# A change to a kernel

A Trainium2 kernel in raw Bass. Each change is traced through the code before it is run; then its result is given, and at the end why.

## The inputs

From the reference program:

~~~python
kernel_name = 'mk_recurrent_d2_jaxref_r8_03f8a8'
~~~

The reference program's inputs, by name, type and shape:

~~~text
L0_attn_x: float32 [8, 512, 128]
L0_attn_Wz: float32 [128, 128]
L0_attn_bz: float32 [128]
L0_attn_Wx: float32 [128, 128]
L0_attn_bx: float32 [128]
L0_attn_WB: float32 [128, 16]
L0_attn_bB: float32 [16]
L0_attn_WC: float32 [128, 16]
L0_attn_bC: float32 [16]
L0_attn_Wdt: float32 [128, 128]
L0_attn_bdt: float32 [128]
L0_attn_A_log: float32 [128, 16]
L0_attn_Wout: float32 [128, 128]
L0_attn_bout: float32 [128]
L0_ffn_router_w: float32 [8, 128]
L0_ffn_w1_w: float32 [8, 512, 128]
L0_ffn_w1_b: float32 [8, 512]
L0_ffn_w2_w: float32 [8, 128, 512]
L0_ffn_w2_b: float32 [8, 128]
L0_ffn_wg_w: float32 [8, 512, 128]
L0_ffn_wg_b: float32 [8, 512]
L1_attn_WQ: float32 [128, 128]
L1_attn_WK: float32 [128, 128]
L1_attn_WV: float32 [128, 128]
L1_ffn_w_ln1: float32 [128]
L1_ffn_Wq: float32 [128, 1024]
L1_ffn_Wkva: float32 [128, 48]
L1_ffn_Wkvb: float32 [16, 512]
L1_ffn_Wo: float32 [1024, 128]
L1_ffn_w_ln2: float32 [128]
L1_ffn_Wgate: float32 [128, 8]
L1_ffn_expert_bias: float32 [8]
L1_ffn_Wg: float32 [8, 128, 64]
L1_ffn_Wu: float32 [8, 128, 64]
L1_ffn_Wd: float32 [8, 64, 128]
L1_ffn_sWg: float32 [1, 128, 64]
L1_ffn_sWu: float32 [1, 128, 64]
L1_ffn_sWd: float32 [1, 64, 128]
~~~

## The kernel

This version passes the check below. Parts that the changes do not touch are left out, as marked.

~~~python
from contextlib import ExitStack
import numpy as np
import concourse.bass as bass
from concourse import mybir
ALU = mybir.AluOpType
ACT = mybir.ActivationFunctionType
AX = mybir.AxisListType.X
F32 = mybir.dt.float32
BF16 = mybir.dt.bfloat16
F32R = mybir.dt.float32r
U32 = mybir.dt.uint32
P = 128
B, L = 8, 512
J = L // P
NS = 16
E, FF = 8, 512
# ... lines 17 to 21 left out
MT = E * I1 // P
# ... lines 23 to 38 left out
    ("before", [P, P]), ("ones", [P, P]), ("steps", [P, T]), ("tiles", [P, NT]),
# ... lines 40 to 46 left out
LAYER0_ONLY = {"before", "ones", "steps", "tiles", "router0"}
# ... lines 48 to 51 left out
COUNTS = ("before", "ones", "steps", "tiles")
# ... lines 53 to 57 left out
def two_layers(nc, x, w, out, xs, ys):
    with ExitStack() as ctx:
        def sb(name, shape, dt=F32):
            return ctx.enter_context(nc.sbuf_tensor(name, shape, dt))
        def sems(names, scope=ctx):
            return [scope.enter_context(nc.semaphore(n)) for n in names.split()]
# ... lines 64 to 70 left out
        bank = [ctx.enter_context(nc.psum_tensor(f"bank{i}", [P, 2, L], F32)) for i in range(4)]
        def bk(i):
            return bank[i // 2][:, i % 2, :]
# ... lines 74 to 118 left out
    def link(ins):
        count[0] += 1
        ins.then_inc(sem, 1)
        eng.wait_ge(sem, count[0])
# ... lines 123 to 129 left out
def scan_tiles(nc, ctx):
    def sb(name, shape, dt=F32):
        return ctx.enter_context(nc.sbuf_tensor("sc_" + name, shape, dt))
# ... lines 133 to 139 left out
class Scan:
# ... lines 141 to 173 left out
        af, v, s, c = self.nc.scalar.activation, self.v, self.s, self.c
# ... lines 175 to 189 left out
    def decay(self, act, b, k):
# ... lines 191 to 195 left out
        for j in range(PER):
            state = PER * k + j
            last = self.nc.scalar.activation(self.v["a"][:, n % 2, j, 1:L], self.v["dt"][:, 1:L], ACT.Exp,
                                             scale=self.neg_a[:, state:state + 1])
# ... lines 200 to 246 left out
        to = v["ub"] if k >= 1 else v["y"]
# ... lines 248 to 266 left out
def route(nc, sems_of_stage, bk, c, x, xs, t):
# ... lines 268 to 271 left out
    with ExitStack() as own:
        def sb(name, shape, dt=F32):
            return own.enter_context(nc.sbuf_tensor(name, shape, dt))
# ... lines 275 to 289 left out
        slot = sb("slot", [P, T, E])
# ... lines 291 to 312 left out
        with nc.Block() as block:
            @block.sync
            def _(sp):
# ... lines 316 to 332 left out
                late = 0
# ... lines 334 to 372 left out
            def _(pe):
                mm = nc.tensor.matmul
# ... lines 375 to 381 left out
                            last = nc.tensor.transpose(bk(b % 4)[:, j * P:(j + 1) * P], rows_all[:, b * J + j, :], c["ident"][:])
# ... lines 383 to 471 left out
            def _(pool):
                link = chain_of(pool, s["pool_chain"])
                g_ = nc.gpsimd
# ... lines 475 to 609 left out
def experts0(nc, sems_of_stage, bk, c, xs, ys, t):
# ... lines 611 to 613 left out
    with ExitStack() as own:
        def sb(name, shape, dt=F32):
            return own.enter_context(nc.sbuf_tensor(name, shape, dt))
# ... lines 617 to 639 left out
        with nc.Block() as block:
            @block.sync
            def _(sp):
# ... lines 643 to 652 left out
                for m in range(NT):
                    w, half = divmod(m, 2)
# ... lines 655 to 665 left out
            def _(pe):
                mm = nc.tensor.matmul
# ... lines 668 to 673 left out
                        last = nc.tensor.transpose(bk(4)[:, i * P:(i + 1) * P], xrow[:, 2 * w + i, :], c["ident"][:])
# ... lines 675 to 737 left out
            def _(act):
# ... lines 739 to 767 left out
                def late(m):
                    at = chunk_due(m)
                    return m >= 2 and at is not None and at[1] % 2 == 0
# ... lines 771 to 844 left out
def top_two(v, dve, link, t, s, turn):
    prob, small, gates, rank, cmp_a, cmp_b, c = (t[k] for k in "prob small gates rank cmp_a cmp_b c".split())
# ... lines 847 to 861 left out
    v.tensor_tensor(gates[:], gates[:], over(2), ALU.mult).then_inc(s["gates_ready"], 1)
SLOTS = 24
WHEN = dict(
# ... lines 865 to 867 left out
    heads_a=27, heads_b=30, squares=31, roots2=31, scale2=32, turn2=33, router=35, rank=38, gates_a=38, gates_b=39, ups_a=39, ups_b=40, ups_c=41,
# ... lines 869 to 879 left out
LAST_SLOT = SLOTS * B - 1
RING = 3
HEADS_KEPT = 5
ROWS_KEPT = 3
DENS, INVERT, SPREAD, TAKE = 7, 8, 8, 11
def layer1(nc, sems_of_stage, bk, bank, c, x, ys, out, t):
# ... lines 886 to 889 left out
    with ExitStack() as own:
        def sb(name, shape, dt=F32):
            return own.enter_context(nc.sbuf_tensor(name, shape, dt))
        xt = sb("xt", [P, 3, J, P])
        xn = sb("xn", [P, ROWS_KEPT, J, P])
# ... lines 895 to 897 left out
        mean_sq, rrms2, ssq = sb("mean_sq", [P, J]), sb("rrms2", [P, J]), sb("ssq", [P, J])
        expert_out = sb("expert_out", [P, 2, J, P])
        grow0 = sb("grow0", [P, J, P])
        xr = grow0
        prob, small = sb("prob", [P, J, E]), sb("small", [P, J, 4])
        rank, gates = sb("rank", [P, J, E]), sb("gates", [P, J, E])
        srow = sb("srow", [P, 2, J, P])
        kk = sb("kk", [P, 2, L])
# ... lines 906 to 909 left out
        q_kind = sb("q_kind", [P, 3, L])
        neg_max = sb("neg_max", [P, 2, 4, J])
        turned_rows = sb("turned_rows", [32 + J * E, 2, P])
        neg_max_t, gates_t = turned_rows[0:4 * J, :, :], kk[32:32 + E, 0, :]
        gates_rows = turned_rows[32:32 + J * E, 0, :]
        probs = sb("probs", [P, RING, 2, L])
        o = sb("o", [P, HEADS_KEPT, L])
        dens, recs, rec_wide = sb("dens", [P, 16]), sb("recs", [P, 16]), sb("rec_wide", [P, L])
        work_a, work_b = sb("work_a", [P, L]), sb("work_b", [P, L])
# ... lines 919 to 921 left out
        x2 = sb("x2", [P, J, P])
        hm = sb("hm", [P, MT + 1, L])
# ... lines 924 to 926 left out
        xm, xm_t, ffn = work_a, work_b, work_a
        def rows_of(tile):
            return tile[:].rearrange("p (j d) -> p j d", j=J)
        names = ("x_in moe0_ready tanh0_ready grow_ready var_ready rstd_ready rrms_ready xn_ready xnt_psum xnt_ready xr_ready xrt_psum xrt_ready "
                 "xts_in k_psum k_used kk_ready kr_ready rope_psum rope_used rope_ready lat_psum lat_ready vaug_psum vaug_ready "
                 "qk1_psum qk1_ready v1_psum v1_ready s1_psum max1_ready p1_ready pt_psum pt_ready rden1_ready av1_psum srow_ready "
                 "wide_psum den_psum den_ready rec_psum max_psum max_used nmt_psum nmt_ready st_psum p_ready av_done o_ready dens_in recip_ready rec_out rec_in yn_ready "
                 "att_psum x2_ready ssq_ready rrms2_ready xm_ready xmt_psum xmt_ready logits_psum logits_used shifted exp_ready gates_ready "
                 "gates_psum gates_t_ready gates_out gates_in g1_psum silu1_ready u1_psum hm1_ready hm_ready moe_psum moe_ready tanh_ready "
                 "out_ready stored dve_chain pool_chain moe0_parts tanh0_parts grow_parts")
        s = dict(zip(names.split(), sems_of_stage(" ".join("l1_" + n for n in names.split()), own, taken)))
        max_in = sems_of_stage("l1_max_in0 l1_max_in1", own, taken)
        q_in = sems_of_stage("l1_q_in0 l1_q_in1", own, taken)
        rows_gathered = t["rows_gathered"]
        first_rows = sems_of_stage(" ".join(f"l1_first_rows{j}" for j in range(J)), own, taken)
        key_groups = (((0, 0),), ((1, 0), (3, 3 * P)), ((2, 0),))
        KG = len(key_groups)
        query_groups = (((3, 0),), ((2, 0), (0, 3 * P)), ((1, 0),))
# ... lines 945 to 953 stand in the diff
                eng.wait_ge(s["rope_ready"], 2 * m + kind + 1)
# ... lines 955 to 972 left out
        def quad_due(slot, after):
            quad, rest = divmod(slot - after, 6)
            return quad if rest == 0 and 0 <= quad < 4 * B else None
        QUADS, SLOT0, SLOT1 = 4 * B, -SLOTS - 6, SLOTS * B + SLOTS + 2
        with nc.Block() as block:
            @block.sync
            def _(sp):
# ... lines 980 to 1024 left out
                for slot in range(SLOT0, SLOT1):
# ... lines 1026 to 1045 left out
                    if slot == WHEN["latents0"]:
# ... lines 1047 to 1049 left out
                        spread_gates(b)
                    if (at := scan_due(slot, "fetch")) is not None:
# ... lines 1052 to 1058 stand in the diff
            def _(pe):
                mm = nc.tensor.matmul
                tr = nc.tensor.transpose
                ident = c["ident"]
                held = {}
                def claim(n, taker, count):
                    if n in held:
                        pe.wait_ge(*held[n])
                    held[n] = (taker, count)
                    return bk(n)
                def keep_clock(to, n):
                    for _ in range(n):
                        mm(to[:, 0:L], t["ident16"][:], t["mask16"][:].unsqueeze(1).to_broadcast([P, J, P]), start=True, stop=True)
                def scores(slot):
# ... lines 1073 to 1079 left out
                    if slot >= 1:
                        pe.wait_ge(s["p_ready"], slot)
# ... lines 1082 to 1138 left out
                def rows_to_t(to, rows, sem):
                    for j in range(J):
                        last = tr(to[:, j * P:(j + 1) * P], rows[:, j, :], ident[:])
                    last.then_inc(s[sem], 1)
# ... lines 1143 to 1153 left out
                def gate_part(b, n, to):
                    mm(claim(to, s["silu1_ready"], (MT + 1) * b + n + 1), c["wg1"][:, n * P:(n + 1) * P], xm_t[:],
                       start=True, stop=True).then_inc(s["g1_psum"], 1)
                def up_part(b, n, to):
                    mm(claim(to, s["hm1_ready"], (MT + 1) * b + n + 1), c["wu1"][:, n * P:(n + 1) * P], xm_t[:],
                       start=True, stop=True).then_inc(s["u1_psum"], 1)
                def down_part(b, j, to):
                    for n in range(MT + 1):
                        last = mm(to[:, j * P:(j + 1) * P], hm[:, n, j * P:(j + 1) * P], c["wd1"][:, n * P:(n + 1) * P],
                                  start=(n == 0), stop=(n == MT))
                    return last
                def heads_part(to, b, g, j):
                    return mm(to[:, j * P:(j + 1) * P], o[:, (4 * b + g) % HEADS_KEPT, j * P:(j + 1) * P], wvo[:, g, :],
                              start=(g == 0 and j == 0), stop=(g == 3 and j == J - 1))
                def last_reciprocals():
                    turned_dens = claim(6, s["den_ready"], 1)
                    wide = claim(7, s["yn_ready"], QUADS)
                    rows = o[:, (QUADS - 1) % HEADS_KEPT, :]
                    pe.wait_ge(s["o_ready"], QUADS)
# ... lines 1173 to 1186 stand in the diff
                    if 0 <= slot < SLOTS * B:
                        scores(slot)
                    if 0 <= quad < QUADS:
                        maxima(quad, j)
                    if 0 <= slot < SLOTS * B:
# ... lines 1192 to 1204 left out
                    if (at := scan_due(slot, "z")) is not None:
                        scan.project("z", claim(at[1], scan.s["sc_z"], at[0] + 1), xn_ts[:])
                    if (at := scan_due(slot, "bc")) is not None:
                        pe.wait_ge(s["xts_in"], 16 * (at[0] - SCANNED + 1))
                        scan.project("bc", claim(at[1], scan.s["sc_bc"], at[0] + 1), xn_ts[:])
                    if (at := scan_due(slot, "dt")) is not None:
# ... lines 1211 to 1223 stand in the diff
                        last.then_inc(s["att_psum"], 1)
                    if (b := due(slot, "turn_xn")) is not None:
                        to = claim(7, s["xnt_ready"], b + 1)
                        if b == 0:
                            keep_clock(to, 34)
                        pe.wait_ge(s["xn_ready"], b + 1)
                        rows_to_t(to, xn[:, b % ROWS_KEPT, :, :], "xnt_psum")
                    if (b := due(slot, "turn_xr")) is not None:
                        pe.wait_ge(s["xr_ready"], b + 1)
                        rows_to_t(claim(6, s["xrt_ready"], b + 1), xr, "xrt_psum")
                    if (b := due(slot, "turn2")) is not None:
                        to = claim(7, s["xmt_ready"], b + 1)
# ... lines 1236 to 1242 stand in the diff
                        pe.wait_ge(s["xrt_ready"], b + 1)
                        mm(claim(5, s["k_used"], b + 1), wk_kind[:, 0, :], xr_t[:], start=True, stop=True)
                        mm(claim(6, s["k_used"], b + 1), wk_kind[:, 1, :], xr_t[:], start=True, stop=True).then_inc(s["k_psum"], 1)
                    if (b := due(slot, "router")) is not None:
                        pe.wait_ge(s["xmt_ready"], b + 1)
                        to = claim(7, s["logits_used"], b + 1)
# ... lines 1249 to 1259 left out
                    if (b := due(slot, "values")) is not None:
                        if b == 0:
                            keep_clock(bk(3), 7)
                        to = claim(5, s["vaug_ready"], b + 1)
# ... lines 1264 to 1298 stand in the diff
                        to = claim(6, s["gates_t_ready"], b + 1)
                        tr(to[0:J * E, 0:P], gates[:].rearrange("p j e -> p (j e)"), ident[:]).then_inc(s["gates_psum"], 1)
                    if (b := due(slot, "qk1")) is not None:
                        pe.wait_ge(s["xnt_ready"], b + 1)
                        mm(claim(5, s["qk1_ready"], 2 * b + 1), c["wq1"][:], xn_t[:], start=True, stop=True).then_inc(s["qk1_psum"], 1)
                        mm(claim(6, s["qk1_ready"], 2 * b + 2), c["wk1"][:], xn_t[:], start=True, stop=True).then_inc(s["qk1_psum"], 1)
# ... lines 1305 to 1326 left out
                    if (b := due(slot, "average1")) is not None:
                        pe.wait_ge(s["pt_ready"], 3 * b + 3)
                        pe.wait_ge(s["v1_ready"], b + 1)
                        to = claim(5, s["srow_ready"], b + 1)
                        for i in range(J):
                            for kt in range(i + 1):
                                gk, col = {0: (0, 0), 1: (1, 0), 3: (1, 3 * P), 2: (2, 0)}[kt]
# ... lines 1334 to 1347 stand in the diff
                    if slot == LAST_SLOT:
                        to = claim(5, s["moe_ready"], B - 1)
                        pe.wait_ge(s["hm_ready"], B - 1)
                        down_part(B - 2, 0, to)
            @block.scalar
            def _(act):
                af = nc.scalar.activation
                def exponentials(slot):
# ... lines 1356 to 1361 left out
                    af(probs[:, slot % RING, :, 0:width], bank[1][:, :, 0:width], ACT.Exp, scale=0.125).then_inc(s["p_ready"], 1)
                def take_quad(quad):
                    act.wait_ge(s["av_done"], KG * (quad + 1))
                    if quad >= HEADS_KEPT:
                        act.wait_ge(s["att_psum"], (quad - HEADS_KEPT) // 4 + 1)
                    af(o[:, quad % HEADS_KEPT, :], bk(4), ACT.Copy).then_inc(s["o_ready"], 1)
                def take_maxima(quad):
# ... lines 1369 to 1371 left out
                    af(neg_max_t[:, quad % 2, :], bk(7)[0:4 * J, 0:P], ACT.Copy).then_inc(s["nmt_ready"], 1)
# ... lines 1373 to 1380 left out
                def silus(b, first, last_n, banks):
                    for n, at in zip(range(first, last_n), banks):
                        act.wait_ge(s["g1_psum"], (MT + 1) * b + n + 1)
                        if n == 0 and b >= 1:
                            act.wait_ge(s["moe_psum"], b)
                        af(hm[:, n, :], bk(at), ACT.Silu).then_inc(s["silu1_ready"], 1)
                for slot in range(SLOT0, SLOT1):
# ... lines 1388 to 1403 left out
                    if due(slot, "silu0") == 0:
                        for j in range(J):
                            act.wait_ge(s["moe0_parts"], j + 1)
                            af(grow0[:, j, :], expert_out[:, 0, j, :], ACT.Tanh, scale=0.5).then_inc(s["tanh0_parts"], 1)
# ... lines 1408 to 1417 stand in the diff
                        af(xn_t[:], bk(7), ACT.Copy).then_inc(s["xnt_ready"], 1)
                    if (b := due(slot, "turn_xr")) is not None:
                        act.wait_ge(s["xrt_psum"], b + 1)
                        af(xr_t[:], bk(6), ACT.Copy, scale=c["ln1"][:]).then_inc(s["xrt_ready"], 1)
                    if (b := due(slot, "turn2")) is not None:
                        act.wait_ge(s["xmt_psum"], b + 1)
                        act.wait_ge(s["ssq_ready"], b + 1)
                        af(xm_t[:], bk(7), ACT.Copy, scale=c["ln2"][:]).then_inc(s["xmt_ready"], 1)
# ... lines 1426 to 1428 left out
                    if (b := due(slot, "key")) is not None:
                        act.wait_ge(s["kk_ready"], b + 1)
                        af(kr[:, b % 2, :], kk[:, b % 2, :], ACT.Copy).then_inc(s["kr_ready"], 1)
                    if (b := due(slot, "latents0")) is not None:
                        latents(b, 0)
                    if slot == WHEN["latents0"]:
                        query_rows(act, 0, 0, 1)
                    if (b := due(slot, "latents1")) is not None:
                        latents(b, 1)
# ... lines 1438 to 1451 stand in the diff
                            act.wait_ge(s["gates_out"], 16 * b)
                        af(gates_rows, bk(6)[0:J * E, 0:P], ACT.Copy).then_inc(s["gates_t_ready"], 1)
                    if (b := due(slot, "qk1")) is not None:
                        for n, to in ((0, q1), (1, k1)):
                            act.wait_ge(s["qk1_psum"], 2 * b + n + 1)
                            af(to[:], bk(5 + n), ACT.Copy, scale=(float(P) ** -0.5 if n == 0 else 1.0)).then_inc(s["qk1_ready"], 1)
                        act.wait_ge(s["v1_psum"], b + 1)
                        af(v1[:].rearrange("p j d -> p (j d)"), bk(7), ACT.Copy).then_inc(s["v1_ready"], 1)
                    if (b := due(slot, "scores1")) is not None:
                        act.wait_ge(s["max1_ready"], b + 1)
                        act.wait_ge(q_in[1], 96 * (b + 1))
                        for g in range(KG):
                            for i, at in query_groups[g]:
                                n = (i + 1) * P
                                last = af(p1[:, g, at:at + n], bk(5 + g)[:, at:at + n], ACT.Exp, bias=neg_max1[:, i:i + 1],
                                          accum_out=den1[:, i:i + 1])
                            last.then_inc(s["p1_ready"], 1)
                    if (b := due(slot, "turn1")) is not None:
                        if b >= 2:
                            act.wait_ge(s["hm_ready"], b - 1)
                        for g in range(KG):
                            width = sum(L - kt * P for kt, _ in key_groups[g])
                            act.wait_ge(s["pt_psum"], 3 * b + g + 1)
# ... lines 1475 to 1481 stand in the diff
                g_ = nc.gpsimd
                for slot in range(SLOT0, SLOT1):
                    if slot == SCAN_START - 7:
                        for k in range(2):
                            for what in range(2):
                                scan.load_rows(pool, SCANNED, k, what)
                    for what, ahead in ((0, 7), (1, 5)):
                        if (at := chunk_due(slot, -ahead)) is not None and at > (SCANNED, 1):
                            if at == (SCANNED, 2) and what == 0:
                                pool.wait_ge(q_in[0], 96)
                            scan.load_rows(pool, *at, what)
                    if (b := due(slot, "gather")) is not None:
                        if b == 1:
                            pool.wait_ge(s["grow_parts"], J)
# ... lines 1496 to 1503 left out
                    if (b := due(slot, "roots")) is not None:
                        pool.wait_ge(s["var_ready"], b + 1)
                        link(g_.tensor_scalar(spread2[:], mv[:, :, 1], EPS, None, ALU.add))
                        g_.tensor_tensor(rstd[:], spread2[:], t["minus_half"][:], ALU.pow).then_inc(s["rstd_ready"], 1)
# ... lines 1508 to 1511 left out
                        g_.tensor_tensor(rrms[:], spread2[:], t["minus_half"][:], ALU.pow).then_inc(s["rrms_ready"], 1)
# ... lines 1513 to 1517 left out
            def _(dve):
# ... lines 1519 to 1527 left out
                    v.scalar_tensor_tensor(grow0[:, j, :], grow0[:, j, :], 1.0, expert_out[:, 0, j, :], ALU.add, ALU.mult).then_inc(s["grow_parts"], 1)
# ... lines 1529 to 1534 left out
                def reduce_maxima(quad, j):
# ... lines 1536 to 1542 left out
                    last.then_inc(s["max_used"], 1)
                def rope(b, tile):
# ... lines 1545 to 1556 left out
                    v.tensor_tensor(q_kind[:, 1, :], bk(5), sin_q[:], ALU.mult)
                    v.tensor_tensor(turned[:, 1, :], bk(6), cos_q[:], ALU.mult).then_inc(s["rope_used"], 1)
# ... lines 1559 to 1564 stand in the diff
                    v.tensor_tensor(hm[:, n, :], bk(at), hm[:, n, :], ALU.mult).then_inc(s["hm1_ready"], 1)
                scan.finish(dve, SCANNED - 1, bk(2))
                for slot in range(SLOT0, SLOT1):
                    quad, j = divmod(slot + LEAD, 6)
                    if 0 <= quad < QUADS:
# ... lines 1570 to 1582 left out
                    if (at := scan_due(slot, "gate")) is not None:
                        scan.gate(dve, at[0])
# ... lines 1585 to 1593 stand in the diff
                        dve.wait_ge(s["x_in"], 16)
                        for j in range(J):
# ... lines 1596 to 1613 left out
                    if (b := due(slot, "end0")) is not None and b >= 1:
                        dve.wait_ge(s["tanh0_ready"], b)
                        v.scalar_tensor_tensor(grow0[:], grow0[:], 1.0, expert_out[:, 0, :, :], ALU.add, ALU.mult).then_inc(s["grow_ready"], 1)
                        dve.wait_ge(s["grow_ready"], b)
                        dve.wait_ge(scan.s["sc_rows"], b + 1)
                        link(v.scalar_tensor_tensor(grow0[:], t["scan"]["rows"][:, b % 3, :, :], 0.5, grow0[:], ALU.mult, ALU.mult))
                        dve.wait_ge(s["x_in"], 16 * (b + 1))
                        link(v.tensor_tensor(xt[:, b % 3, :, :], xt[:, b % 3, :, :], grow0[:], ALU.add))
                        for j in range(J):
                            last = v.bn_stats(stats[:, j, :], xt[:, b % 3, j, :])
                        link(last)
# ... lines 1625 to 1633 stand in the diff
                            dve.wait_ge(s["x2_ready"], b - ROWS_KEPT + 1)
                        for j in range(J):
                            last = v.tensor_scalar(xn[:, b % ROWS_KEPT, j, :], xt[:, b % 3, j, :], mv[:, j, 0:1], rstd[:, j:j + 1],
                                                   ALU.subtract, ALU.mult)
                        last.then_inc(s["xn_ready"], 1)
                    if (b := due(slot, "scale")) is not None:
                        dve.wait_ge(s["xn_ready"], b + 1)
                        dve.wait_ge(s["rrms_ready"], b + 1)
                        v.tensor_tensor(xr[:], xn[:, b % ROWS_KEPT, :, :], rrms[:].unsqueeze(2).to_broadcast([P, J, P]), ALU.mult).then_inc(s["xr_ready"], 1)
# ... lines 1643 to 1651 stand in the diff
                            dve.wait_ge(s["rope_ready"], 4 * b)
                        v.tensor_tensor(kk[:, b % 2, :], bk(5), cos_k[:], ALU.mult)
                        v.scalar_tensor_tensor(turned[:, 0, :], bk(6), c["one_row"][:], sin_k[:], ALU.add, ALU.mult).then_inc(s["k_used"], 1)
                        dve.wait_ge(s["k_used"], b + 1)
                        v.tensor_tensor(kk[:, b % 2, :], kk[:, b % 2, :], turned[:, 0, :], ALU.add).then_inc(s["kk_ready"], 1)
                    if (b := due(slot, "router")) is not None:
                        dve.wait_ge(s["logits_psum"], b + 1)
                        v.tensor_tensor(prob[:], bk(7).rearrange("p (j e) -> p j e", j=J)[:, :, 0:E],
                                        c["bias1"][:].unsqueeze(1).to_broadcast([P, J, E]), ALU.add).then_inc(s["logits_used"], 1)
# ... lines 1661 to 1666 left out
                    if (b := due(slot, "rank")) is not None:
                        if b >= 1:
# ... lines 1669 to 1681 stand in the diff
                            dve.wait_ge(s["s1_psum"], 3 * b + g + 1)
# ... lines 1683 to 1694 stand in the diff
                        v.tensor_tensor(hm[:, 0:MT, :], hm[:, 0:MT, :], gate_wide[:], ALU.mult).then_inc(s["hm_ready"], 1)
# ... lines 1696 to 1699 left out
                    if (b := due(slot, "turn1")) is not None:
                        dve.wait_ge(s["p1_ready"], 3 * b + 3)
# ... lines 1702 to 1712 stand in the diff
                        dve.wait_ge(s["rden1_ready"], b + 1)
                        if b >= 2:
                            dve.wait_ge(s["out_ready"], b - 1)
                        v.tensor_tensor(srow[:, b % 2, :, :], bk(5).rearrange("p (j d) -> p j d", j=J),
                                        rden1[:].unsqueeze(2).to_broadcast([P, J, P]), ALU.mult).then_inc(s["srow_ready"], 1)
                    if (quad := quad_due(slot, INVERT)) is not None and quad < QUADS - 1:
                        dve.wait_ge(s["dens_in"], 16 * (quad + 1))
# ... lines 1720 to 1728 stand in the diff
    lane = rows % 64
# ... lines 1730 to 1813 left out
~~~

## The check

Each version is built for the chip and then run in the instruction-level simulator with its race detector on. The run must end, and the outputs must be finite and agree with the reference within bounds. A version can fail by a data race, a semaphore race, a deadlock, NaN or inf, wrong values, a read of memory that it has not written, or a refusal by the build. The simulator fills memory that was never written with NaN and refuses most reads of bytes that still belong to an earlier tile.

## Change 1, to the kernel above

~~~diff
--- before.py
+++ after.py
@@ -945,9 +945,13 @@
         def due(slot, what):
             b, rest = divmod(slot - WHEN[what], SLOTS)
             return b if rest == 0 and 0 <= b < B else None
-        def late(slot, what):
-            b = due(slot - 3, what)
+        def late(slot, what, by=3):
+            b = due(slot - by, what)
             return b if b == B - 2 else b if (b := due(slot, what)) != B - 2 else None
+        def x2_of(b):
+            return x2 if b < B - 1 else xn[:, b % ROWS_KEPT, :, :]
+        def xm_of(b):
+            return rows_of(xm) if b < B - 1 else grow0[:]
         def query_rows(eng, b, tile, kind):
             m = 2 * b + tile
             if kind < 2:
@@ -1052,7 +1056,7 @@
                         fetch_turned(at[0])
                     if (at := scan_due(slot, "store")) is not None:
                         scan.store_bc(sp, at[0])
-                    if (b := late(slot, "result")) is not None:
+                    if (b := late(slot, "result", 8)) is not None:
                         store(b)
                 sp.wait_ge(s["stored"], 16 * B)
             @block.tensor
@@ -1173,14 +1177,52 @@
                     for j in range(J):
                         last = mm(turned_dens[:, 4 * j:4 * j + 4], rows[:, j * P:(j + 1) * P], ident[:, LAT:P:32], start=True, stop=True)
                     last.then_inc(s["den_psum"], 1)
-                    down_part(B - 2, 2, bk(5))
+                    pe.wait_ge(s["yn_ready"], QUADS - 2)
+                    for j in range(J):
+                        for g in range(2):
+                            heads_part(bk(2), B - 1, g, j)
                     pe.wait_ge(s["den_ready"], 1)
                     for j in range(J):
                         for h in range(4):
                             last = mm(wide[32 * h:32 * h + 32, j * P:(j + 1) * P], prob[:, j, h:h + 1].to_broadcast([P, 32]), ident[:],
                                       start=True, stop=True)
                     last.then_inc(s["rec_psum"], 1)
+                    for g in range(2, 4):
+                        pe.wait_ge(s["yn_ready"], QUADS - 3 + g)
+                        for j in range(J):
+                            last = heads_part(bk(2), B - 1, g, j)
+                    last.then_inc(s["att_psum"], 1)
+                    down_part(B - 2, 2, bk(5))
                     down_part(B - 2, 3, bk(5)).then_inc(s["moe_psum"], 1)
+                def last_experts():
+                    b = B - 1
+                    pe.wait_ge(s["max_used"], 6 * QUADS)
+                    for n, to in enumerate((7, 5, 6, 4, 1)):
+                        gate_part(b, n, to)
+                    up_part(b, 0, 0)
+                    pe.wait_ge(s["x2_ready"], B)
+                    up_part(b, 1, 2)
+                    pe.wait_ge(s["gates_ready"], B)
+                    for j in range(J):
+                        last = tr(bk(3)[0:E, j * P:(j + 1) * P], gates[:, j, :], ident[:])
+                    last.then_inc(s["gates_psum"], 1)
+                    for n, to in ((2, 7), (3, 5), (4, 6)):
+                        up_part(b, n, to)
+                    pe.wait_ge(s["gates_t_ready"], B)
+                    for n, to in enumerate((4, 1, 0, 2)):
+                        pick = ident[32:32 + E, 32 + 2 * n:34 + 2 * n].unsqueeze(2).to_broadcast([E, 2, 64])
+                        mm(claim(to, s["hm_ready"], B + n), pick, gates_t, start=True, stop=True).then_inc(s["wide_psum"], 1)
+                def last_down():
+                    b = B - 1
+                    to = claim(5, s["moe_ready"], B)
+                    pe.wait_ge(s["hm1_ready"], (MT + 1) * B)
+                    for n in (MT, 0, 1, 2, 3):
+                        if n < MT:
+                            pe.wait_ge(s["hm_ready"], B + n)
+                        for j in range(J):
+                            last = mm(to[:, j * P:(j + 1) * P], hm[:, n, j * P:(j + 1) * P], c["wd1"][:, n * P:(n + 1) * P],
+                                      start=(n == MT and j == 0), stop=(n == MT - 1 and j == J - 1))
+                    last.then_inc(s["moe_psum"], 1)
                 scan.project_out(pe, SCANNED - 1, bk(2))
                 for slot in range(SLOT0, SLOT1):
                     quad, j = divmod(slot + LEAD, 6)
@@ -1211,13 +1253,13 @@
                         scan.project("dt", claim(at[1], scan.s["sc_dtr"], at[0] + 1), xn_ts[:])
                     if (at := scan_due(slot, "x")) is not None:
                         scan.project("x", claim(at[1], scan.s["sc_u"], at[0] + 1), xn_ts[:])
-                    if (b := due(slot, "heads_a")) is not None:
+                    if (b := due(slot, "heads_a")) is not None and b < B - 1:
                         to = claim(5, s["x2_ready"], b + 1)
                         pe.wait_ge(s["yn_ready"], 4 * b + 3)
                         for j in range(J):
                             for g in range(3):
                                 heads_part(to, b, g, j)
-                    if (b := due(slot, "heads_b")) is not None:
+                    if (b := due(slot, "heads_b")) is not None and b < B - 1:
                         pe.wait_ge(s["yn_ready"], 4 * (b + 1))
                         for j in range(J):
                             last = heads_part(bk(5), b, 3, j)
@@ -1236,7 +1278,7 @@
                         if b == B - 1:
                             keep_clock(to, 16)
                         pe.wait_ge(s["xm_ready"], b + 1)
-                        rows_to_t(to, rows_of(xm), "xmt_psum")
+                        rows_to_t(to, xm_of(b), "xmt_psum")
                     if (b := due(slot, "key")) is not None:
                         if b == 0:
                             keep_clock(bk(3), 3)
@@ -1264,35 +1306,22 @@
                         for j in range(J):
                             last = mm(to[:, j * P:(j + 1) * P], xr_t[:, j * P:(j + 1) * P], c["wlat"][:].unsqueeze(1).to_broadcast([P, P // LAT, LAT]), start=True, stop=True)
                         last.then_inc(s["vaug_psum"], 1)
-                    if (b := due(slot, "gates_a")) is not None:
+                    if due(slot, "gates_a") == B - 1:
+                        last_experts()
+                    elif (b := due(slot, "gates_a")) is not None:
                         gate_part(b, 0, 7)
                         gate_part(b, 1, 5)
                         gate_part(b, 2, 6)
-                    if (b := due(slot, "gates_b")) is not None:
+                    if (b := due(slot, "gates_b")) is not None and b < B - 1:
                         gate_part(b, 3, 7)
                         gate_part(b, 4, 5)
-                        if b == B - 1:
-                            pe.wait_ge(s["gates_ready"], B)
-                            pe.wait_ge(s["p_ready"], SLOTS * B)
-                            for j in range(J):
-                                last = tr(bank[1][0:E, 1, j * P:(j + 1) * P], gates[:, j, :], ident[:])
-                            last.then_inc(s["gates_psum"], 1)
-                    if (b := due(slot, "ups_a")) is not None:
+                    if (b := due(slot, "ups_a")) is not None and b < B - 1:
                         up_part(b, 0, 6)
-                    if (b := due(slot, "ups_b")) is not None:
-                        if b == B - 1:
-                            pe.wait_ge(s["gates_t_ready"], B)
-                            pe.wait_ge(s["max_used"], 6 * QUADS)
-                            for n in range(MT):
-                                for half in range(2):
-                                    e = 32 + 2 * n + half
-                                    last = mm(bank[n // 2][64 * half:64 * half + 64, n % 2, :], ident[32:32 + E, e:e + 1].to_broadcast([E, 64]),
-                                              gates_t, start=True, stop=True)
-                            last.then_inc(s["wide_psum"], 1)
+                    if (b := due(slot, "ups_b")) is not None and b < B - 1:
                         up_part(b, 1, 5)
                         up_part(b, 2, 6)
                         up_part(b, 3, 7)
-                    if (b := due(slot, "ups_c")) is not None:
+                    if (b := due(slot, "ups_c")) is not None and b < B - 1:
                         up_part(b, 4, 5)
                     if (b := due(slot, "turn_gates")) is not None and b < B - 1:
                         pe.wait_ge(s["gates_ready"], b + 1)
@@ -1334,14 +1363,14 @@
                                 last = mm(to[:, i * P:(i + 1) * P], p1_t[:, gk, col + (i - kt) * P:col + (i - kt + 1) * P], v1[:, kt, :],
                                           start=(kt == 0), stop=(kt == i))
                         last.then_inc(s["av1_psum"], 1)
-                    if (b := due(slot, "down_a")) is not None and b != B - 2:
+                    if due(slot, "down_a") == B - 1:
+                        last_down()
+                    elif (b := due(slot, "down_a")) is not None and b != B - 2:
                         to = claim(5, s["moe_ready"], b + 1)
-                        if b == B - 1:
-                            keep_clock(to, 4)
                         pe.wait_ge(s["hm_ready"], b + 1)
                         for j in range(J // 2):
                             down_part(b, j, to)
-                    if (b := due(slot, "down_b")) is not None and b != B - 2:
+                    if (b := due(slot, "down_b")) is not None and b < B - 2:
                         for j in range(J // 2, J):
                             last = down_part(b, j, bk(5))
                         last.then_inc(s["moe_psum"], 1)
@@ -1408,10 +1437,11 @@
                     elif (b := due(slot, "silu0")) is not None:
                         act.wait_ge(s["moe0_ready"], b)
                         af(grow0[:], expert_out[:, 0, :, :], ACT.Tanh, scale=0.5).then_inc(s["tanh0_ready"], 1)
-                    if (b := due(slot, "squares")) is not None:
+                    if slot == LAST_SLOT + 2 or ((b := due(slot, "squares")) is not None and b < B - 1):
+                        b = B - 1 if slot == LAST_SLOT + 2 else b
                         act.wait_ge(s["x2_ready"], b + 1)
                         for j in range(J):
-                            last = af(work_b[:, j * P:(j + 1) * P], x2[:, j, :], ACT.Square, accum_out=ssq[:, j:j + 1])
+                            last = af(work_b[:, j * P:(j + 1) * P], x2_of(b)[:, j, :], ACT.Square, accum_out=ssq[:, j:j + 1])
                         last.then_inc(s["ssq_ready"], 1)
                     if (b := due(slot, "turn_xn")) is not None:
                         act.wait_ge(s["xnt_psum"], b + 1)
@@ -1438,14 +1468,14 @@
                     if (b := due(slot, "values")) is not None:
                         act.wait_ge(s["vaug_psum"], b + 1)
                         af(vaug[:, b % 2, :, 0:LAT], bk(5).rearrange("p (j f) -> p j f", j=J)[:, :, 0:LAT], ACT.Copy).then_inc(s["vaug_ready"], 1)
-                    if (b := due(slot, "gates_a")) is not None:
+                    if due(slot, "gates_a") == B - 1:
+                        silus(B - 1, 0, 5, (7, 5, 6, 4, 1))
+                        act.wait_ge(s["gates_psum"], B)
+                        af(gates_t, bk(3)[0:E, :], ACT.Copy).then_inc(s["gates_t_ready"], 1)
+                    elif (b := due(slot, "gates_a")) is not None:
                         silus(b, 0, 3, (7, 5, 6))
-                    if (b := due(slot, "gates_b")) is not None:
+                    if (b := due(slot, "gates_b")) is not None and b < B - 1:
                         silus(b, 3, 5, (7, 5))
-                        if b == B - 1:
-                            act.wait_ge(s["gates_psum"], B)
-                            act.wait_ge(s["gates_out"], 16 * (B - 1))
-                            af(gates_t, bank[1][0:E, 1, :], ACT.Copy).then_inc(s["gates_t_ready"], 1)
                     if (b := due(slot, "turn_gates")) is not None and b < B - 1:
                         act.wait_ge(s["gates_psum"], b + 1)
                         if b >= 1:
@@ -1475,7 +1505,7 @@
                             af(p1_t[:, g, 0:width], bk(5 + g)[:, 0:width], ACT.Copy).then_inc(s["pt_ready"], 1)
                     if (b := late(slot, "final")) is not None:
                         act.wait_ge(s["moe_ready"], b + 1)
-                        af(ffn[:], x2[:].rearrange("p j d -> p (j d)"), ACT.Tanh, scale=0.5).then_inc(s["tanh_ready"], 1)
+                        af(rows_of(ffn), x2_of(b), ACT.Tanh, scale=0.5).then_inc(s["tanh_ready"], 1)
             @block.gpsimd
             def _(pool):
                 link = chain_of(pool, s["pool_chain"])
@@ -1559,6 +1589,12 @@
                     dve.wait_ge(s["rope_used"], 2 * b + tile + 1)
                     v.tensor_tensor(q_kind[:, 0, :], q_kind[:, 0, :], turned[:, 0, :], ALU.subtract).then_inc(s["rope_ready"], 1)
                     v.tensor_tensor(q_kind[:, 1, :], q_kind[:, 1, :], turned[:, 1, :], ALU.add).then_inc(s["rope_ready"], 1)
+                def take_heads(quad):
+                    dve.wait_ge(s["rec_in"], 16 * (quad + 1))
+                    v.tensor_tensor(o[:, quad % HEADS_KEPT, :], o[:, quad % HEADS_KEPT, :], rec_wide[:], ALU.mult).then_inc(s["yn_ready"], 1)
+                def add_heads(b, at):
+                    dve.wait_ge(s["att_psum"], b + 1)
+                    v.tensor_tensor(x2_of(b), xn[:, b % ROWS_KEPT, :, :], bk(at).rearrange("p (j d) -> p j d", j=J), ALU.add).then_inc(s["x2_ready"], 1)
                 def hidden(b, n, at):
                     dve.wait_ge(s["u1_psum"], (MT + 1) * b + n + 1)
                     dve.wait_ge(s["silu1_ready"], (MT + 1) * b + n + 1)
@@ -1585,9 +1621,11 @@
                     if slot == LAST_SLOT + 1:
                         dve.wait_ge(s["den_psum"], 1)
                         v.reciprocal(prob[:, :, 0:4], bk(6)[:, 0:4 * J].rearrange("p (j h) -> p j h", j=J)).then_inc(s["den_ready"], 1)
+                        take_heads(QUADS - 2)
                         dve.wait_ge(s["rec_psum"], 1)
                         rows = o[:, (QUADS - 1) % HEADS_KEPT, :]
                         v.tensor_tensor(rows, rows, bk(7), ALU.mult).then_inc(s["yn_ready"], 1)
+                        add_heads(B - 1, 2)
                     if (at := scan_due(slot, "out")) is not None:
                         scan.finish(dve, at[0], bk(at[1]))
                     if due(slot, "combine") == 0:
@@ -1625,9 +1663,8 @@
                         for j in range(J):
                             last = v.bn_aggr(mv[:, j, :], stats[:, j, :])
                         last.then_inc(s["var_ready"], 1)
-                    if (b := due(slot, "heads_b")) is not None:
-                        dve.wait_ge(s["att_psum"], b + 1)
-                        v.tensor_tensor(x2[:], xn[:, b % ROWS_KEPT, :, :], bk(5).rearrange("p (j d) -> p j d", j=J), ALU.add).then_inc(s["x2_ready"], 1)
+                    if (b := due(slot, "heads_b")) is not None and b < B - 1:
+                        add_heads(b, 5)
                     if (b := due(slot, "norm")) is not None:
                         dve.wait_ge(s["rstd_ready"], b + 1)
                         if b >= ROWS_KEPT:
@@ -1643,9 +1680,9 @@
                     if (b := due(slot, "scale2")) is not None:
                         dve.wait_ge(s["x2_ready"], b + 1)
                         dve.wait_ge(s["rrms2_ready"], b + 1)
-                        if b >= 1:
+                        if 1 <= b < B - 1:
                             dve.wait_ge(s["stored"], 16 * b)
-                        v.tensor_tensor(rows_of(xm), x2[:], rrms2[:].unsqueeze(2).to_broadcast([P, J, P]), ALU.mult).then_inc(s["xm_ready"], 1)
+                        v.tensor_tensor(xm_of(b), x2_of(b), rrms2[:].unsqueeze(2).to_broadcast([P, J, P]), ALU.mult).then_inc(s["xm_ready"], 1)
                     if (b := due(slot, "key")) is not None:
                         dve.wait_ge(s["k_psum"], b + 1)
                         if b >= 1:
@@ -1669,13 +1706,20 @@
                             dve.wait_ge(s["gates_psum"], b)
                         dve.wait_ge(s["rope_ready"], 4 * min(b + 3, B))
                         top_two(v, dve, link, dict(prob=prob, small=small, rank=rank, gates=gates, cmp_a=cmp_a, cmp_b=cmp_b, c=c), s, b)
-                    if (b := due(slot, "ups_a")) is not None:
+                    if due(slot, "ups_a") == B - 1:
+                        for n, at in enumerate((0, 2, 7, 5, 6)):
+                            hidden(B - 1, n, at)
+                        for n, at in enumerate((4, 1, 0, 2)):
+                            dve.wait_ge(s["wide_psum"], n + 1)
+                            dve.wait_ge(s["hm1_ready"], (MT + 1) * (B - 1) + n + 1)
+                            v.tensor_tensor(hm[:, n, :], bk(at), hm[:, n, :], ALU.mult).then_inc(s["hm_ready"], 1)
+                    elif (b := due(slot, "ups_a")) is not None:
                         hidden(b, 0, 6)
-                    if (b := due(slot, "ups_b")) is not None:
+                    if (b := due(slot, "ups_b")) is not None and b < B - 1:
                         hidden(b, 1, 5)
                         hidden(b, 2, 6)
                         hidden(b, 3, 7)
-                    if (b := due(slot, "ups_c")) is not None:
+                    if (b := due(slot, "ups_c")) is not None and b < B - 1:
                         hidden(b, 4, 5)
                     if (b := due(slot, "scores1")) is not None:
                         for g in range(KG):
@@ -1683,12 +1727,6 @@
                             for i, at in query_groups[g]:
                                 last = v.tensor_reduce(neg_max1[:, i:i + 1], bk(5 + g)[:, at:at + (i + 1) * P], AX, ALU.max, negate=True)
                         last.then_inc(s["max1_ready"], 1)
-                    if slot == WHEN["gate_hidden"] + SLOTS * (B - 1):
-                        dve.wait_ge(s["wide_psum"], 1)
-                        dve.wait_ge(s["hm1_ready"], (MT + 1) * B)
-                        for n in range(MT):
-                            last = v.tensor_tensor(hm[:, n, :], bank[n // 2][:, n % 2, :], hm[:, n, :], ALU.mult)
-                        last.then_inc(s["hm_ready"], 1)
                     if (b := due(slot, "gate_hidden")) is not None and b < B - 1:
                         dve.wait_ge(s["gates_in"], 32 * (b + 1))
                         dve.wait_ge(s["hm1_ready"], (MT + 1) * (b + 1))
@@ -1702,11 +1740,12 @@
                         v.reciprocal(rden1[:], den1[:]).then_inc(s["rden1_ready"], 1)
                     if (b := late(slot, "down_b")) is not None:
                         dve.wait_ge(s["moe_psum"], b + 1)
-                        v.tensor_tensor(x2[:], x2[:], bk(5).rearrange("p (j d) -> p j d", j=J), ALU.add).then_inc(s["moe_ready"], 1)
-                    if (b := late(slot, "result")) is not None:
+                        v.tensor_tensor(x2_of(b), x2_of(b), bk(5).rearrange("p (j d) -> p j d", j=J), ALU.add).then_inc(s["moe_ready"], 1)
+                    if (b := late(slot, "result", 8)) is not None:
+                        dve.wait_ge(s["moe_ready"], b + 1)
+                        link(v.scalar_tensor_tensor(srow[:, b % 2, :, :], srow[:, b % 2, :, :], 0.5, x2_of(b), ALU.mult, ALU.mult))
                         dve.wait_ge(s["tanh_ready"], b + 1)
-                        link(v.scalar_tensor_tensor(rows_of(ffn), rows_of(ffn), 1.0, x2[:], ALU.add, ALU.mult))
-                        link(v.scalar_tensor_tensor(rows_of(ffn), srow[:, b % 2, :, :], 0.5, rows_of(ffn), ALU.mult, ALU.mult))
+                        link(v.scalar_tensor_tensor(rows_of(ffn), rows_of(ffn), 1.0, srow[:, b % 2, :, :], ALU.add, ALU.mult))
                         v.tensor_tensor(rows_of(ffn), rows_of(ffn), xt[:, b % 3, :, :], ALU.add).then_inc(s["out_ready"], 1)
                     if (b := due(slot, "average1")) is not None:
                         dve.wait_ge(s["av1_psum"], b + 1)
@@ -1720,9 +1759,8 @@
                         if quad >= 1:
                             dve.wait_ge(s["rec_out"], 16 * quad)
                         v.reciprocal(recs[:], dens[:]).then_inc(s["recip_ready"], 1)
-                    if (quad := quad_due(slot, TAKE)) is not None and quad < QUADS - 1:
-                        dve.wait_ge(s["rec_in"], 16 * (quad + 1))
-                        v.tensor_tensor(o[:, quad % HEADS_KEPT, :], o[:, quad % HEADS_KEPT, :], rec_wide[:], ALU.mult).then_inc(s["yn_ready"], 1)
+                    if (quad := quad_due(slot, TAKE)) is not None and quad < QUADS - 2:
+                        take_heads(quad)
         nc.all_engine_barrier(sems_to_clear=span(taken))
 def shape_tables():
     rows = np.arange(P)
~~~

### Trace

1. Hunks in order.
 - Helpers: `late` gains `by`. `x2_of(7)` is `xn[:, 1]`, and `xm_of(7)` is `grow0`.
 - SP: `store` of batch 6 moves from 3 to 8 slots late.
 - PE `last_reciprocals`: batch 7 heads go to bank 2; `att_psum`; `down_part(B - 2, 2..3)` moves after them.
 - PE `last_experts` and `last_down`: banks 0 to 7, with `hm_ready` counted B to B+3.
 - PE loop: `heads_*`, `gates_*`, `ups_*` and `down_*` exclude batch 7. `turn2` reads `xm_of`.
 - ACT: squares of batch 7 move to slot 193; five SiLUs and `gates_t` from bank 3; the `gates_out` wait goes; tanh reads `x2_of`.
 - DVE: `take_heads`, `add_heads`; the `stored` wait of `scale2` goes for batch 7; gated products per bank; `result` is reordered and uses `srow` in place.

2. Numbers: B=8, QUADS=32, LAST_SLOT=191, and the loop ends at slot 217. For batch 7, `heads_b` was 198, `scale2` is 200, `turn2` 201, `router` 203, `rank` and `gates_a` 206, `ups_a` 207.

3. Does the reciprocal chain deadlock? `quad < QUADS - 2` supplies 30 counts of `yn_ready`; the last is quad 29 at slot 6·29+11=185. PE waits for 30, then for `den_ready`. DVE at 192 does the reciprocal, then `take_heads(30)` for 31, then waits `rec_psum`. PE issues `rec_psum` before its wait for 31 (g=2), and g=3 waits for 32, which the DVE product gives. `take_heads(30)` needs `rec_in` of 496, with quad 30 spread near slot 188. No cycle appears.

4. Is bank 2 free for the heads? It is half of `bank[1]`, read by the exponentials. PE has waited `o_ready` 32, which ACT gives after `av_done` 96, after the last probabilities. Only g=0, j=0 has `start`; that clears the bits of the whole bank, so the other columns first overwrite and then accumulate, as the Trainium skill's PSUM page states. `add_heads(B - 1, 2)` waits `att_psum` 8, and `up_part(b, 1, 2)` follows `x2_ready` 8.

5. Do the expert claims close? Gates take 7, 5, 6, 4, 1. Bank 5 was held for `moe_ready` 7, which DVE gives at the late `down_b`; the old `heads_a` at 195 needed that count before DVE's 198, so it precedes 207. Bank 4's last quad was taken before `o_ready` 32, and `max_used` 192 covers the maxima banks. Ups use 0, 2, 7, 5, 6; claims of 7, 5, 6 wait SiLU counts 36, 37, 38. Wide outputs 4, 1, 0, 2 wait SiLU 39, 40 and `hm1` 36, 37. DVE consumes all five hidden parts, then the four wides; `rank` at 206 gives `gates_ready` before 207. This closes.

6. Are the gate operands legal? `ident[32:40, 32+2n:34+2n]` widened to 2×64 gives 128 columns, on the same start partition 32 as `gates_t`. Output row half·64+r gets expert 2n+half. The dropped `gates_out` wait concerned `gates_rows`, in `turned_rows`; `gates_t` is in `kk[32:40, 0]`, so the destination differs.

7. `last_down`: counts of `hm_ready` are 7 from batches 0 to 6, then 8, 9, 10, 11. PE waits 8+n per n after n=MT, whose product is covered by `hm1_ready` 40. One `start`, then accumulation, is sound. `moe_psum` reaches 8 once.

8. New homes. `xn[:, 1]` for batch 7: `turn_xn` and `scale` readers precede `att_psum` 8 on PE and DVE. `grow0` was `xr`; PE read it in `turn_xr` before the PE instruction that gives `att_psum` 8, which DVE waited. Squares overwrite `work_b`, which is `xm_t`; batch 6's last printed reader is at 185, in front of `att_psum` 8 on PE, and ACT waits `x2_ready` 8. These close.

9. `x2_of` returns `x2` without `[:]` and passes it to `tensor_tensor` and `activation`, while the old lines wrote `x2[:]`. Whether the builder takes a handle is not shown; nothing is rested on it.

10. `result`: `srow` is scaled in place after `moe_ready`, and `link` waits for completion. The next product waits `tanh_ready`, then the sum with `xt`. Values equal (tanh+1)·0.5·srow·x2 + xt. Batch 6's srow half 0 has no later writer, since there is no batch 8.

11. `ffn` is `work_a`. Who protects the batch 6 store from the next write? DVE gives `out_ready` 7, SP then runs `store(6)`, whose DMA raises `stored` to 112. The old `scale2` of batch 7 had `dve.wait_ge(s["stored"], 16 * b)`, 112, before writing `xm`, which is the same `work_a`. That guard also ordered batch 7's tanh, through `xm_ready`, `xmt_psum` and on to `moe_ready` 8. The body of `store` is left out, but that guard on a write of `work_a` shows what the store reads.

12. Now the guard is `if 1 <= b < B - 1`, so batch 7 skips it. The next writer of `work_a` is ACT: `act.wait_ge(s["moe_ready"], b + 1)` and `af(rows_of(ffn), x2_of(b), ACT.Tanh, ...)`. Tracing `moe_ready` 8 backwards: DVE `down_b`, PE `moe_psum` 8, `hm_ready`, `hm1_ready`, `xmt_ready`, `xm_ready`, DVE `scale2`. None waits `stored`. DVE's own order gives only that its `out_ready` 7 came before, which orders the start of the store and not its read.

13. Could another DMA wait order it? The DMA page of the Trainium skill says only the full completion semaphore gives the ordering; a queue does not. The printed wait for `stored` after batch 6 is SP's final `16 * B`, at the end. Some ACT and SP lines are left out, but no printed line gives ACT that order. The store is also now five slots later, nearer the tanh.

14. Weighing: the bank claims, counts and heads chain close. The open access is ACT's tanh of batch 7 into `work_a` against the DMA read of batch 6's result. It is a write against an unordered read even if timing usually keeps them apart, so the race detector is the likely first to object. The handle operand is a lesser doubt. The forecast is a data race.

Verdict before the run: it fails with a data race (chance of passing: 22 in 100).

### Result

The version was refused by the build.

~~~text
AssertionError: matmul: the stationary operand (lhsT) lowers to [[128, 8], [1, 2], [0, 64]], which must be a [K, M] pattern with exactly one free dimension (got 3 dims including the partition dim); slice or rearrange lhsT so its free dims merge (the compiler back end: "RHS AP can only have one free dimension")
  line 116, in two_layers: layer1(nc, sems_of_stage, bk, bank, c, x, ys, out, locals())
  line 1062, in layer1: @block.tensor
  line 1310, in _: last_experts()
  line 1214, in last_experts: mm(claim(to, s["hm_ready"], B + n), pick, gates_t, start=True, stop=True).then_inc(s["wide_psum"], 1)
~~~

## Trying a fix

The build refuses the stationary operand of `mm` in `last_experts`. The change builds `pick` from 8 partitions stepping 128, 2 expert columns stepping 1 and 64 copies stepping 0: `[[128, 8], [1, 2], [0, 64]]`. Steps 1 and 0 cannot merge into one free dimension, which step 6 missed when it counted 128 columns. The repair can use two matmuls per claimed bank, as in the replaced code: one expert column broadcast to [8, 64] for each half, and one increment of `wide_psum` after the second. No other printed stationary operand has this form. A second operand slip is the one step 9 left open: `x2_of` returns the tensor handle `x2` where the replaced lines passed the pattern `x2[:]`. Returning `x2[:]` there covers every caller on the scalar and vector engines.

~~~diff
--- before.py
+++ after.py
@@ -950,5 +950,5 @@
             return b if b == B - 2 else b if (b := due(slot, what)) != B - 2 else None
         def x2_of(b):
-            return x2 if b < B - 1 else xn[:, b % ROWS_KEPT, :, :]
+            return x2[:] if b < B - 1 else xn[:, b % ROWS_KEPT, :, :]
         def xm_of(b):
             return rows_of(xm) if b < B - 1 else grow0[:]
@@ -1211,6 +1211,10 @@
                     pe.wait_ge(s["gates_t_ready"], B)
                     for n, to in enumerate((4, 1, 0, 2)):
-                        pick = ident[32:32 + E, 32 + 2 * n:34 + 2 * n].unsqueeze(2).to_broadcast([E, 2, 64])
-                        mm(claim(to, s["hm_ready"], B + n), pick, gates_t, start=True, stop=True).then_inc(s["wide_psum"], 1)
+                        wide = claim(to, s["hm_ready"], B + n)
+                        for half in range(2):
+                            e = 32 + 2 * n + half
+                            last = mm(wide[64 * half:64 * half + 64, :], ident[32:32 + E, e:e + 1].to_broadcast([E, 64]),
+                                      gates_t, start=True, stop=True)
+                        last.then_inc(s["wide_psum"], 1)
                 def last_down():
                     b = B - 1
~~~

Each stationary operand now has one free dimension of step 0 and count 64, and `x2_of` always returns an access pattern. The halves write disjoint quadrants, so their two `start` flags do not disturb each other, and `wide_psum` still reaches 4. The refusal hid any fault of order. The batch 7 tanh still writes `work_a` with no printed wait for the batch 6 store, so a data race is the likelier outcome. Chance of passing: 32 in 100.

The patched version failed with a data race.

~~~text
RaceCondition: Single-core race (core 0)
WRITE(work_a) without proper synchronization with prior op READ(work_a) that updates l1_stored to 112, but this WRITE only waited on l1_stored >= 96. The prior op is SDMA packets on HWDGE queue of SP (qSPDynamicHW) engines 0,1,2,3,4,5,6,7,8,9,10,11,12,13,14,15 (#467 on engine 0).
Prior Instruction I-7047 :  SP DMACopy wait:S[l1_out_ready]>=7 out=[dt.float32@out_set+393216:[[128, 128], [16384, 4], [1, 128]]] in=[dt.float32@work_a_set:[[512, 128], [128, 4], [1, 128]]] queue=qSPDynamicHW mode=Copy oob_is_err=True cce_op=AluOpType.bypass single_packet=False ant_dge_precooked=True  update:S[l1_stored]+=16
Current Instruction I-12988 : ACT Activation wait:S[l1_moe_ready]>=8 out=[dt.float32@work_a_set:[[512, 128], [1, 512]]] in=[dt.float32@xn_set+512:[[1536, 128], [1, 512]], 0, 0.5, 0] func=ActivationFunctionType.Tanh  update:S[l1_tanh_ready]++1
~~~

### A second try, on top of the first

The run shows that the first cause was right and both operand refusals are gone; another fault, the race of steps 11 to 14, now shows. The prior instruction is SP's batch 6 store: it waits `l1_out_ready` >= 7, reads `work_a` and raises `l1_stored` from 96 to 112. The current one is ACT's batch 7 tanh, reading `xn` at offset 512 and writing `work_a` as `ffn`; it waits `l1_moe_ready` >= 8 and is ordered only after `l1_stored` >= 96. The change narrowed the `scale2` guard to `1 <= b < B - 1`, because batch 7's `xm` moved to `grow0`, and so dropped the wait for 16 * 7 = 112. ACT must supply it before the tanh, now the next write of `work_a`. Restoring it in `scale2` would not do: DVE reaches the batch 7 `scale2` at slot 200 and gives `out_ready` 7, for which the batch 6 store waits, only at slot 201.

~~~diff
--- before.py
+++ after.py
@@ -1510,4 +1510,6 @@
                     if (b := late(slot, "final")) is not None:
                         act.wait_ge(s["moe_ready"], b + 1)
+                        if b == B - 1:
+                            act.wait_ge(s["stored"], 16 * b)
                         af(rows_of(ffn), x2_of(b), ACT.Tanh, scale=0.5).then_inc(s["tanh_ready"], 1)
             @block.gpsimd
~~~

The wait for 112 is complete only when the batch 6 store has ended, so the tanh follows its read of `work_a`. The store needs only `out_ready` 7, which DVE gives from tanh 7 without needing tanh 8, so no cycle appears. The batch 7 store follows `out_ready` 8 and hence this wait, so its increment is safe. The remaining risk is a later race, likely in the reused `xn` or `grow0`. Chance of passing: 77 in 100.

The patched version passed the check.

The run confirms that the two patches together pass; the patched version was not run on a chip. The last patch cures the race: the batch 7 tanh gives up only its overlap with the batch 6 store, while the first patch has eight selector matmuls in place of four. A wait in DVE's batch 7 `down_b`, before `moe_ready` 8, would also do. "both operand refusals are gone" claims too much: only the matmul's was shown, and no printed run tested `x2[:]` alone.

## Why change 1 failed

The stationary operand may have one free dimension, by the build's message. Two free dims, each with a count above 1, merge only when the outer step equals the inner step times the inner count; here that product is 0·64 = 0 against an outer step of 1. Before the change, `ident[32:32 + E, e:e + 1].to_broadcast([E, 64])` kept to one.

A second rule decides the race: a DMA's full completion count shows that it has finished reading its source, and here a wait for that count is what orders the later write by ACT. The signal that lets the DMA start does not order its read. Before the change, DVE's wait in `scale2` of batch 7 reached the tanh through the chain to `moe_ready`.

On a chip. The build refuses this version, so no program exists and nothing reaches a chip.

The trace in hindsight. Step 6 went wrong. It asked "Are the gate operands legal?" and closed on the column count, "128 columns", and the start partition. It never asked whether a stationary operand may have two free dims. The removed lines, with one matmul per half, showed where to test it.

Steps 11 to 13 held: the run of the first try reported the lost order between the batch 6 store and the tanh. Step 14 ranked this fault first, though a build refusal precedes any race; the verdict of failure was right, but the forecast kind was not, and the data race appeared only in the run of the first try.

Step 9 left the handle `x2` open. The patched version passes `x2[:]`, and no printed run shows what the bare handle would have done.

To carry over. When a change slices, reshapes or broadcasts a stationary operand, write its [step, count] pairs and check that the free dims merge into one; a step-1 dim over a step-0 dim, each with a count above 1, does not. When a buffer moves and its wait goes, look for every later access of the old buffer that relied on that wait.
